# A change to a kernel

A Trainium2 kernel in raw Bass. Each change is traced through the code before it is run; then its result is given, and at the end why.

## The inputs

The reference program's inputs, by name, type and shape:

~~~text
x: float32 [32, 112, 256]
ctx_1024: float32 [32, 375, 256]
mask_BxS2_bk1: bool [32, 375]
L0_attn_q_a: float32 [16, 256, 64]
L0_attn_q_b: float32 [16, 64, 16]
L0_attn_k_a: float32 [16, 256, 64]
L0_attn_k_b: float32 [16, 64, 16]
L0_attn_v_w: float32 [256, 256]
L0_attn_v_b: float32 [256]
L0_attn_o_w: float32 [256, 256]
L0_attn_o_b: float32 [256]
L0_xattn_Wq: float32 [256, 512]
L0_xattn_Wkv: float32 [256, 1024]
L0_xattn_Wo: float32 [512, 256]
L0_xattn_ln_x_g: float32 [256]
L0_xattn_ln_x_b: float32 [256]
L0_xattn_ln_l_g: float32 [256]
L0_xattn_ln_l_b: float32 [256]
L0_xattn_ln_o_g: float32 [256]
L0_xattn_ln_o_b: float32 [256]
L0_ffn_router_w: float32 [256, 8]
L0_ffn_router_b: float32 [8]
L0_ffn_W1: float32 [8, 256, 128]
L0_ffn_b1: float32 [8, 128]
L0_ffn_W2: float32 [8, 128, 256]
L0_ffn_b2: float32 [8, 256]
L1_attn_W_DQ: float32 [256, 64]
L1_attn_W_UQ: float32 [64, 256]
L1_attn_W_QR: float32 [64, 128]
L1_attn_W_DKV: float32 [256, 64]
L1_attn_W_UK: float32 [64, 256]
L1_attn_W_UV: float32 [64, 256]
L1_attn_W_KR: float32 [256, 8]
L1_attn_W_O: float32 [256, 256]
L1_xattn_Wq: float32 [256, 256]
L1_xattn_Wk: float32 [256, 256]
L1_xattn_Wv: float32 [256, 256]
L1_xattn_Wo: float32 [256, 256]
L1_xattn_bo: float32 [256]
L1_ffn_wq: float32 [256, 256]
L1_ffn_wk: float32 [256, 256]
L1_ffn_wv: float32 [256, 256]
L1_ffn_wp: float32 [256, 256]
L1_ffn_wo: float32 [256, 256]
L1_ffn_ln1_g: float32 [256]
L1_ffn_ln1_b: float32 [256]
L1_ffn_ln2_g: float32 [256]
L1_ffn_ln2_b: float32 [256]
L1_ffn_sel_w: float32 [256, 32]
L1_ffn_keys: float32 [32, 256, 128]
L1_ffn_values: float32 [32, 128, 256]
~~~

## The kernel

This version passes the check below. Parts that the changes do not touch are left out, as marked.

~~~python
from contextlib import ExitStack
import numpy as np
import concourse.bass as bass
from concourse import mybir
F32 = mybir.dt.float32
U8 = mybir.dt.uint8
ACT = mybir.ActivationFunctionType
ALU = mybir.AluOpType
AX_X = mybir.AxisListType.X
P = 128
T = 112
D = 256
DC = D // P
H = 16
HD = D // H
SLOT = 32
HS = P // SLOT
HG = H // HS
# ... lines 19 to 22 left out
XH, XD = 8, 64
# ... lines 24 to 26 left out
RP = 2 * T - 1
RPW = RP + 1
EPS = 1e-5
# ... lines 30 to 77 left out
def bc(ap, axis, n):
    v = ap.unsqueeze(axis)
    shape = list(v.shape)
    shape[axis] = n
    return v.to_broadcast(shape)
class Chain:
    def __init__(self, eng, sem, once=None):
        self.eng, self.sem, self.once = eng, sem, once
# ... lines 86 to 101 left out
    def link(self, ins):
        self.eng.wait_ge(self.sem, self.inc(ins))
    def link_apart(self, ins):
        ins.then_inc(self.once, 1)
        self.eng.wait_ge(self.once, 1)
        self.eng.sem_clear(self.once)
def over(eng, n, body, chain=None):
# ... lines 109 to 125 left out
def at_least(eng, sem, n):
    if not isinstance(n, int) or n > 0:
        eng.wait_ge(sem, n)
# ... lines 129 to 150 left out
def decoder(nc, t):
    NB = t["x"].shape[0]
    whole = ExitStack()
    with whole:
        def allocators(stack, tag):
            def sb(name, shape, dt=F32):
                return stack.enter_context(nc.sbuf_tensor(f"{tag}_{name}", shape, dt))
            def psum(name, shape=(P, 512)):
                return stack.enter_context(nc.psum_tensor(f"{tag}_{name}", list(shape), F32))
# ... lines 160 to 165 left out
            def sem(name):
                sems.append(nc.alloc_semaphore(f"{tag}_{name}"))
                return sems[-1]
            return sb, psum, sem
        sb, _, _ = allocators(whole, "g")
        X = sb("residual", [P, NB, D])
        C = sb("constants", [P, CONST_W])
        half = sb("minus_half", [P, 4])
        def const(name, parts=P):
            at, width = CONST[name]
            return C[0:parts, at:at + width]
        G = dict(NB=NB, X=X, constants=C, const=const, half=half, alloc=allocators, t=t)
# ... lines 178 to 194 left out
def load_layer0(nc, G, stack, background):
    t, NB = G["t"], G["NB"]
    sb, _, sem = G["alloc"](stack, "w0")
    W = dict(wq=sb("wq", [P, DC, D]), wk=sb("wk", [P, DC, D]), wv=sb("wv", [P, DC, D]),
             wo=sb("wo", [P, HG, D]), vb=sb("vb", [P, D]),
             xq=sb("xq", [P, DC, 512]), xkv=sb("xkv", [P, DC, 1024]), xo=sb("xo", [P, 4, D]),
             lnx=sb("lnx", [P, 2, DC]), lnl=sb("lnl", [P, 2, DC]), lno=sb("lno", [P, 2, D]))
# ... lines 202 to 208 left out
    with ExitStack() as own:
        sbt, psum, sem = G["alloc"](own, "p0")
        low = {n: (sbt(f"{n}a", [P, H // 2, D]), sbt(f"{n}b", [P, H // 2, 2 * HD])) for n in ("q", "k")}
        bank = [psum(f"bank{i}") for i in range(4)]
# ... lines 213 to 265 left out
        def _(dve):
# ... lines 267 to 286 left out
def frames(eng, NB, body, chain=None, ahead=AHEAD, behind=BEHIND, turns=2):
# ... lines 288 to 304 left out
def attention(nc, G, stack, cfg):
    NB, const = G["NB"], G["const"]
    plan = cfg.plan
    U = plan.units
    sb, psum, sem = G["alloc"](stack, cfg.tag)
    scores = [psum("scores0"), psum("scores1")]
# ... lines 311 to 317 left out
    top, minus_top = sb("top", [P, 2, nh]), sb("minus_top", [P, 2, nh])
# ... lines 319 to 350 left out
    def _(sp):
        cfg.sync(sp)
    @block.gpsimd
    def _(pool):
        chain = Chain(pool, pool_chain)
# ... lines 356 to 361 left out
    def _(pe):
# ... lines 363 to 390 left out
    def _(act):
        cfg.act_start(act)
        def body(e, par):
            for s in range(U):
# ... lines 395 to 400 left out
                if unit(e, s, cfg.exp_lag):
# ... lines 402 to 407 left out
                    src = bounded[u % 2] if cfg.bounds else scores[u % 2]
                    for h in range(nh):
                        cols = slice(h * wk, (h + 1) * wk)
                        ins = nc.scalar.activation(probs[u % 2][0:T, cols], src[0:T, cols], ACT.Exp, scale=cfg.scale,
                                                   bias=minus_top[0:T, u % 2, h:h + 1],
# ... lines 413 to 423 left out
    def _(dve):
        chain = Chain(dve, dve_chain, once=dve_once)
# ... lines 426 to 450 left out
class Flow:
    def __init__(self, banks, steps, bankless=("stats", "scale", "scores", "bound", "exp"), ahead=AHEAD, behind=BEHIND, turns=2):
        self.banks, self.names, self.bankless = banks, [name for name, _ in steps], bankless
        self.ahead, self.behind, self.turns = ahead, behind, turns
        self.age = dict(steps)
        self.order = [name for name in self.names if name not in bankless]
        self.n = len(self.order)
    def spot_of(self, name, b):
        return self.order.index(name), b + self.age[name]
def stream(nc, G, stack, cfg):
    NB, plan = G["NB"], cfg.plan
    sb, psum, sem = G["alloc"](stack, cfg.tag)
    cfg.scores = psum("scores", (P, HS * 512))
# ... lines 464 to 471 left out
    def pieces(part, e, par, skip=None):
# ... lines 473 to 481 left out
    def _(sp):
        cfg.sync(sp)
    @block.gpsimd
    def _(pool):
# ... lines 486 to 488 left out
    def _(pe):
# ... lines 490 to 492 left out
    def _(act):
# ... lines 494 to 496 left out
    def _(dve):
        chain = Chain(dve, dve_chain, once=dve_once)
# ... lines 499 to 502 left out
        self.stats, self.mv = sb(f"stats{tag}", [P, 6]), sb(f"mv{tag}", [P, 2])
        self.var, self.rstd = sb(f"var{tag}", [P, 1]), sb(f"rstd{tag}", [P, 1])
        self.var_ready, self.rstd_ready = sem(f"var_ready{tag}"), sem(f"rstd_ready{tag}")
class Phase:
    pairs = False
    bounds = True
    scale = 1.0
# ... lines 510 to 512 left out
        self.nc, self.G, self.W = nc, G, W
        self.X, self.const = G["X"], G["const"]
        self.NB = G["NB"]
    def sync(self, sp):
        pass
    def pool_start(self, pool, chain):
        pass
# ... lines 520 to 525 left out
    def allocate_norm(self, sb, sem, tag=""):
        return Norm(sb, sem, tag)
    def norm_stats(self, n, src, chain):
        nc = self.nc
        chain.link_apart(nc.vector.bn_stats(n.stats[0:T, :], src))
        chain.link(nc.vector.bn_aggr(n.mv[0:T, :], n.stats[0:T, :]))
        nc.vector.tensor_scalar(n.var[0:T, :], n.mv[0:T, 1:2], EPS, None, ALU.add).then_inc(n.var_ready, 1)
    def norm_power(self, pool, n, b):
        pool.wait_ge(n.var_ready, b + 1)
        self.nc.gpsimd.tensor_tensor(n.rstd[0:T, :], n.var[0:T, :], self.G["half"][0:T, 0:1],
                                     ALU.pow).then_inc(n.rstd_ready, 1)
    def norm_scale(self, dve, n, b, dst, src):
        dve.wait_ge(n.rstd_ready, b + 1)
        return self.nc.vector.tensor_scalar(dst, src, n.mv[0:T, 0:1], n.rstd[0:T, :], ALU.subtract, ALU.mult)
    def end_pe(self, pe, name, b, par, c, e, wo):
        nc, ring = self.nc, self.ring
        bank = ring.claim(pe, c, e)
# ... lines 543 to 574 left out
    def ready(self, eng, name, b, claimed=None):
        c, body = self.plan.spot_of(name, b)
        if claimed is None or (claimed - c) % self.ring.size:
            self.ring.emptied(eng, c, body)
# ... lines 579 to 586 left out
        for _, name in last.values():
# ... lines 588 to 597 left out
        bank = self.ring.claim(pe, c, body)
# ... lines 599 to 603 left out
    def pe_columns(self, pe, c, body, w, xT, b, wait):
        bank = self.ring.claim(pe, c, body)
        if wait:
            self.ready(pe, wait, b, c)
        for g in range(DC):
            for f in range(DC):
                ins = self.nc.tensor.matmul(bank[:, g * T:(g + 1) * T], w[:, f, g * P:(g + 1) * P], xT[:, f, :],
                                            start=(f == 0), stop=(f == DC - 1))
        self.ring.filled(ins, c)
    def pe_rows(self, pe, c, body, xT, w, rows):
        bank = self.ring.claim(pe, c, body)
        for f in range(DC):
            ins = self.nc.tensor.matmul(bank[0:rows, 0:w.shape[2]], xT[:, f, :], w[:, f, :],
                                        start=(f == 0), stop=(f == DC - 1))
        self.ring.filled(ins, c)
    def copy_out(self, act, c, body, dst, src_of):
        bank = self.ring.take(act, c, body)
        self.ring.freed(self.nc.scalar.activation(dst, src_of(bank), ACT.Copy), c)
class CausalAttention(Phase):
    tag = "a0"
    width, ck, nt, heads = HS * T, T, HS, HS
    scale = HD ** -0.5
    def __init__(self, nc, G, W):
        super().__init__(nc, G, W)
        self.plan = Plan(4, ["xT"], {0: ["q"], 1: ["stats", "scale", "k"], 2: ["v", "project"], 3: ["spread", "xT"]},
                         late=["project"])
    def allocate(self, sb, sem):
        self.norm = self.allocate_norm(sb, sem)
        self.xn, self.xT = sb("xn", [P, D]), sb("xT", [P, DC, T])
# ... lines 633 to 635 left out
        self.xn_ready = sem("xn_ready")
# ... lines 637 to 649 left out
        W = self.W
        if name == "xT":
            self.pe_transpose(pe, name, b, c, body, self.xn, self.xn_ready, b + 1)
        elif name in ("q", "k"):
# ... lines 654 to 675 left out
    def dve(self, dve, name, b, par, c, body, chain):
        nc, ring, X = self.nc, self.ring, self.X
# ... lines 678 to 692 left out
class LatentAttention(Phase):
    tag = "x0"
    scale = XD ** -0.5 * XD ** -0.5
    def __init__(self, nc, G, W):
        super().__init__(nc, G, W)
        self.plan = Flow(4, [("spread", 3), ("heads0", 3), ("s0", 2), ("q", 1), ("heads1", 3), ("s1", 2), ("k0", 1),
# ... lines 699 to 702 left out
                         bankless=("stats", "again", "scale", "finish", "inverse", "s0", "s1", "s2", "s3"))
    def allocate(self, sb, sem):
        self.norm, self.norm2 = self.allocate_norm(sb, sem), self.allocate_norm(sb, sem, "2")
# ... lines 706 to 714 left out
        self.xn, self.ctx_n = sb("xn", [P, D]), sb("ctx_n", [P, CC, D])
# ... lines 716 to 720 left out
        self.top, self.minus_top = sb("top", [P, 2, 2]), sb("minus_top", [P, 2, 2])
# ... lines 722 to 728 left out
        self.xn_ready, self.ctx_ready = sem("xn_ready"), sem("ctx_ready")
        self.mask_used, self.set_up = sem("mask_used"), sem("set_up")
# ... lines 731 to 738 left out
    def pool_start(self, pool, chain):
        pool.memset(self.ones[:, :], 1.0).then_inc(self.ones_ready, 1)
        pool.wait_ge(self.ones_ready, 1)
        pool.memset(self.keep[:, S2:XK - 1], BIG).then_inc(self.set_up, 1)
        pool.memset(self.keep[:, XK - 1:XK], -BIG).then_inc(self.set_up, 1)
        pool.memset(self.kv[:, :, XK - 1:XK], 0.0).then_inc(self.set_up, 1)
    def pool(self, pool, name, b, par, chain):
        if name == "stats":
            self.norm_power(pool, self.norm, b)
            pool.wait_ge(self.cvar_ready, b + 1)
            self.nc.gpsimd.tensor_tensor(self.crstd[0:CK, :], self.cvar[0:CK, :], self.G["half"][0:CK, 0:CC],
                                         ALU.pow).then_inc(self.crstd_ready, 1)
# ... lines 751 to 754 left out
        elif name == "inverse":
            pool.wait_ge(self.inverse_ready, b + 1)
            self.reuse(pool, "spread", b)
            self.nc.gpsimd.tensor_tensor(self.inverse_wide[0:T, :, :], bc(self.inverse[0:T, :], 2, XD),
                                         self.ones[0:T, :].unsqueeze(2).to_broadcast([T, XH, XD]),
                                         ALU.mult).then_inc(self.wide_ready, 1)
    def pe(self, pe, name, b, par, c, body):
        nc, ring, W = self.nc, self.ring, self.W
# ... lines 763 to 780 left out
        elif name in ("k0", "k1", "k2", "k3"):
# ... lines 782 to 790 left out
        elif name in ("v0", "v1", "v2", "v3"):
# ... lines 792 to 797 left out
        elif name in ("s0", "s1", "s2", "s3"):
# ... lines 799 to 803 left out
            for i in range(2):
                half = slice(XD * i, XD * (i + 1))
# ... lines 806 to 817 left out
        elif name in ("heads0", "heads1"):
            bank = ring.claim(pe, c, body)
            half = int(name[5])
# ... lines 821 to 850 left out
    def act(self, act, name, b, par, c, body):
        nc, ring, W = self.nc, self.ring, self.W
        if name in ("ctx0", "ctx1"):
            f = int(name[3])
            bank = ring.take(act, c, body)
            ring.freed(nc.scalar.activation(self.kv[:, f, 0:S2], bank[:, 0:S2], ACT.Identity,
                                            bias=W["lnx"][:, 1, f:f + 1], scale=W["lnx"][:, 0, f:f + 1]), c)
        elif name == "lat":
            bank = ring.take(act, c, body)
            for f in range(DC):
                ins = nc.scalar.activation(self.kv[:, f, S2:S2 + T], bank[:, f * T:(f + 1) * T], ACT.Identity,
                                           bias=W["lnl"][:, 1, f:f + 1], scale=W["lnl"][:, 0, f:f + 1])
# ... lines 863 to 865 left out
        elif name in ("k0", "k1", "k2", "k3"):
            self.copy_out(act, c, body, self.k[par][:, int(name[1]), :], lambda bank: bank[:, 0:XK])
        elif name in ("v0", "v1", "v2", "v3"):
# ... lines 869 to 871 left out
        elif name in ("s0", "s1", "s2", "s3"):
            m = int(name[1])
            act.wait_ge(self.tops_ready, b * 4 + m + 1)
            for i in range(2):
# ... lines 876 to 878 left out
                nc.scalar.activation(self.probs[u % 4][0:T, :], self.held[m % 2][0:T, i, :], ACT.Exp, scale=self.scale,
                                     bias=self.minus_top[0:T, m % 2, i:i + 1],
# ... lines 881 to 888 left out
    def arrived(self, eng):
        eng.wait_ge(self.W["cross"]["loaded"], 16 * len(self.W["cross"]["loads"]))
    def pe_start(self, pe):
        self.arrived(pe)
    def act_start(self, act):
        self.arrived(act)
        act.wait_ge(self.set_up, 3)
    def dve_start(self, dve, chain):
        self.arrived(dve)
        dve.wait_ge(self.set_up, 3)
    def dve(self, dve, name, b, par, c, body, chain):
        nc, ring, X = self.nc, self.ring, self.X
        ctx = self.ctx[par]
        if name == "stats":
            self.norm_stats(self.norm, X[0:T, b, :], chain)
            dve.wait_ge(self.ctx_loaded[par], loads(b, par))
# ... lines 905 to 910 left out
            nc.vector.tensor_scalar(self.cvar[0:CK, :], self.cmv[0:CK, :, 1], EPS, None,
                                    ALU.add).then_inc(self.cvar_ready, 1)
        elif name in ("s0", "s1", "s2", "s3"):
            m = int(name[1])
            if m == 0:
                dve.wait_ge(self.mask_loaded[par], loads(b, par))
                nc.vector.tensor_scalar(self.keep[0:T, 0:S2], self.mask[par][0:T, :], 2 * BIG, -BIG,
                                        ALU.mult, ALU.add).then_inc(self.mask_used, 1)
# ... lines 919 to 922 left out
            nc.vector.scalar_tensor_tensor(
                self.held[m % 2][0:T, :, :],
                self.scores[0:T, 1024 * (m % 2):1024 * (m % 2 + 1)].rearrange("t (i c) -> t i c", c=512)[:, :, 0:XK], -BIG,
                bc(self.keep[0:T, :], 1, 2), ALU.max, ALU.min).then_inc(self.scores_free, 1)
            dve.wait_ge(self.scores_free, n + 1)
            chain.link(nc.vector.tensor_reduce(self.top[0:T, m % 2, :], self.held[m % 2][0:T, :, :], AX_X, ALU.max))
            nc.vector.tensor_scalar(self.minus_top[0:T, m % 2, :], self.top[0:T, m % 2, :], -self.scale, None,
                                    ALU.mult).then_inc(self.tops_ready, 1)
# ... lines 931 to 941 left out
        elif name == "scale":
            self.norm_scale(dve, self.norm2, b, self.xn[0:T, :], self.xn[0:T, :]).then_inc(self.xn_ready, 1)
# ... lines 944 to 947 left out
        elif name in ("heads0", "heads1"):
            half = int(name[5])
# ... lines 950 to 961 left out
        elif name == "finish":
            project, at = self.plan.spot_of("project", b)
            bank = ring.take(dve, project, at)
            dve.wait_ge(self.out_norm.rstd_ready, b + 1)
# ... lines 966 to 973 left out
def load_context(phase, sp, before_reuse, masks=None):
    ctx = phase.G["t"]["ctx_1024"]
    def load(b, par, before):
# ... lines 977 to 980 left out
        if masks is not None:
            sp.dma_start(phase.mask[par][0:T, :], masks[b].partition_broadcast(T)).then_inc(phase.mask_loaded[par], 16)
# ... lines 983 to 990 left out
def loads(b, par):
    if isinstance(b, int):
        return 16 * (b // 2 + 1)
    return (b - par) * 8 + 16
# ... lines 995 to 1001 left out
        bank = self.ring.claim(pe, c, body)
# ... lines 1003 to 1009 left out
        bank = self.ring.claim(pe, c, body)
# ... lines 1011 to 1016 left out
        bank = self.ring.claim(pe, c, body)
# ... lines 1018 to 1024 left out
        bank = self.ring.claim(pe, c, body)
# ... lines 1026 to 1038 left out
        bank = ring.take(dve, c, body)
# ... lines 1040 to 1045 left out
        bank = self.ring.take(dve, c, body)
        self.ring.freed(self.nc.vector.tensor_tensor(self.X[0:T, b, :], bank[0:T, 0:D], self.X[0:T, b, :], ALU.add), c)
class RotaryAttention(Streamed):
    tag = "a1"
    scale = 24 ** -0.5
    def __init__(self, nc, G, W):
        super().__init__(nc, G, W)
        self.plan = Flow(4, [("stats", 0), ("scores", 2), ("q", 1), ("turnk", 1), ("onT", 4), ("scale", 0), ("heads", 3),
                             ("bound", 2), ("kc", 1), ("xT", 0), ("turnq", 1), ("v", 1), ("c", 0), ("kr", 0), ("exp", 2),
                             ("project", 4), ("back", 3)])
    def allocate(self, sb, sem):
        self.norm = self.allocate_norm(sb, sem)
        self.allocate_end(sb, sem)
        self.xn, self.xT = sb("xn", [P, D]), sb("xT", [P, DC, T])
        self.c, self.kr, self.q_raw = sb("c", [P, T]), sb("kr", [P, T]), sb("q_raw", [P, HG, T])
        self.q_plain, self.q_turned = sb("q_plain", [P, HG, T]), sb("q_turned", [P, HG, T])
        self.kr_plain, self.kr_turned = sb("kr_plain", [P, T]), sb("kr_turned", [P, T])
        self.q = [sb(f"q{i}", [P, HG, T]) for i in range(2)]
        self.k = [sb(f"k{i}", [P, HG, T]) for i in range(2)]
# ... lines 1065 to 1071 stand in the diff
    def dve_start(self, dve, chain):
        for i in range(2):
            self.nc.vector.memset(self.v[i][:], 1.0).then_inc(self.set_up, 1)
# ... lines 1075 to 1084 stand in the diff
            pe.wait_ge(self.q_ready, b + 1)
            self.ready(pe, "kc", b)
            at_least(pe, self.clipped_ready, b)
            for g in range(HG):
                for a in range(HS):
                    slot = slice(SLOT * a, SLOT * (a + 1))
                    ins = nc.tensor.matmul(self.scores[0:T, 512 * a + g * T:512 * a + (g + 1) * T],
                                           self.k[par][slot, g, :], self.q[par][slot, g, :], start=True, stop=True)
            ins.then_inc(self.scored, 1)
        elif name == "xT":
            self.pe_transpose(pe, name, b, c, body, self.xn, self.xn_ready, b + 1)
        elif name in ("c", "kr"):
            bank = ring.claim(pe, c, body)
# ... lines 1098 to 1103 left out
        elif name in ("q", "kc"):
# ... lines 1105 to 1111 left out
        elif name in ("turnq", "turnk"):
            bank = ring.claim(pe, c, body)
            self.ready(pe, "q" if name == "turnq" else "kr", b)
            src = self.q_raw[:].rearrange("p g t -> p (g t)") if name == "turnq" else self.kr[:, :]
# ... lines 1116 to 1133 left out
    def act(self, act, name, b, par, c, body):
        if name == "xT":
            self.copy_out(act, c, body, self.xT[:].rearrange("p f t -> p (f t)"), lambda bank: bank[:, 0:DC * T])
        elif name in ("c", "kr"):
# ... lines 1138 to 1145 left out
        elif name == "exp":
            act.wait_ge(self.clipped_ready, b + 1)
            self.nc.scalar.activation(self.probsT[par][0:T, :, :], self.clipped[0:T, :, :], ACT.Exp,
                                      scale=self.scale).then_inc(self.exped, 1)
# ... lines 1150 to 1153 left out
    def dve(self, dve, name, b, par, c, body, chain):
        nc, ring, X, const = self.nc, self.ring, self.X, self.const
        if name == "stats":
            self.norm_stats(self.norm, X[0:T, b, :], chain)
        elif name == "scale":
            self.reuse(dve, "xT", b)
            self.norm_scale(dve, self.norm, b, self.xn[0:T, :], X[0:T, b, :]).then_inc(self.xn_ready, 1)
        elif name == "bound":
            dve.wait_ge(self.scored, b + 1)
            at_least(dve, self.exped, b)
            nc.vector.scalar_tensor_tensor(self.clipped[0:T, :, :],
                                           self.scores[0:T, :].rearrange("t (a c) -> t a c", c=512)[:, :, 0:HG * T], -80.0,
# ... lines 1166 to 1175 stand in the diff
            chain.link(nc.vector.tensor_tensor(self.kr_plain[:, :], self.kr[:, :], const("cosA"), ALU.mult))
            ring.freed(nc.vector.tensor_tensor(self.kr_turned[:, :], bank[:, 0:T], const("sinA"), ALU.mult), c)
            ring.emptied(dve, c, body)
            chain.link(nc.vector.tensor_tensor(self.kr_turned[:, :], self.kr_turned[:, :], self.kr_plain[:, :],
                                               ALU.add))
        elif name == "kc":
            bank = ring.take(dve, c, body)
            ring.freed(nc.vector.tensor_tensor(self.k[par][:], bank[:, 0:HG * T].rearrange("p (g t) -> p g t", g=HG),
                                               bc(self.kr_turned[:, :], 1, HG), ALU.add), c)
        elif name == "back":
            self.dve_back(dve, b, c, body, chain)
        elif name == "project":
            self.dve_project(dve, b, c, body)
class ContextAttention(Streamed):
    tag = "x1"
    scale = HD ** -0.5
    def __init__(self, nc, G, W):
        super().__init__(nc, G, W)
        self.plan = Flow(4, [("g0", 3), ("headsB", 5), ("back0", 5), ("tr0", 4), ("q", 1), ("k0", 1), ("g1", 3), ("k1", 1),
# ... lines 1195 to 1197 left out
                         bankless=("tr0", "tr1", "tr2", "g0", "g1", "g2", "g3", "rope", "stats", "scale"), ahead=8, behind=5, turns=3)
    def allocate(self, sb, sem):
        self.norm = self.allocate_norm(sb, sem)
        self.allocate_end(sb, sem)
        N = self.plan.turns
        self.ctx = [sb(f"ctx{i}", [P, CC, D]) for i in range(N)]
        self.ctxT = [sb(f"ctxT{i}", [P, DC, S2]) for i in range(N)]
        self.xn, self.xT = sb("xn", [P, D]), sb("xT", [P, DC, T])
# ... lines 1206 to 1209 left out
        self.top, self.top_wide = sb("top", [P, HG, HS]), sb("top_wide", [P, HG, P])
# ... lines 1211 to 1213 left out
        self.xn_ready, self.x_biased, self.turned, self.set_up = sem("xn_ready"), sem("x_biased"), sem("turned"), sem("set_up")
# ... lines 1215 to 1217 left out
    def sync(self, sp):
        NB, ctx = self.NB, self.G["t"]["ctx_1024"]
# ... lines 1220 to 1222 left out
        def place(b, par):
            sp.wait_ge(self.place_ready, b + 1)
            for half in range(2):
                for r in range(2):
                    for a in range(HS):
                        src = 64 * half + 8 * (HS * r + a)
                        dst = SLOT * a + 8 * half
                        sp.dma_start(self.slots[par][dst:dst + 8, r::2, :],
                                     self.kq[src:src + 8, :, :]).then_inc(self.slotted, 16)
        def body(e, par):
            N = self.plan.turns
# ... lines 1234 to 1240 left out
    def act_start(self, act):
        act.wait_ge(self.set_up, 3)
    def pe_start(self, pe):
        pe.wait_ge(self.set_up, 7)
    def dve_start(self, dve, chain):
        nc = self.nc
        for i in range(self.plan.turns):
            nc.vector.memset(self.v[i][:], 1.0).then_inc(self.set_up, 1)
        for i in range(self.plan.turns):
            nc.vector.tensor_copy(self.slots[i][:, :, 0:S2], bc(bc(self.const("row16"), 1, HG)[:, :, 0], 2, S2))
            nc.vector.memset(self.slots[i][:, :, S2:KQ], 0.0).then_inc(self.set_up, 1)
        nc.vector.memset(self.top_wide[:], 0.0).then_inc(self.set_up, 1)
        dve.wait_ge(self.set_up, 7)
# ... lines 1254 to 1262 left out
        nc, ring, W = self.nc, self.ring, self.W
# ... lines 1264 to 1292 left out
        elif name in ("ctx0", "ctx1"):
# ... lines 1294 to 1305 left out
        elif name in ("k0", "k1"):
# ... lines 1307 to 1314 left out
        elif name in ("v0", "v1", "v2"):
            i = int(name[1])
            self.pe_rows(pe, c, body, self.ctxT[par][:, :, i * CK:(i + 1) * CK], W["cv"], CK)
        elif name in ("headsA", "headsB"):
# ... lines 1319 to 1331 left out
        elif name in ("back0", "back1"):
# ... lines 1333 to 1349 left out
    def act(self, act, name, b, par, c, body):
# ... lines 1351 to 1357 left out
        elif name in ("k0", "k1"):
# ... lines 1359 to 1364 left out
        elif name in ("v0", "v1", "v2"):
            self.copy_out(act, c, body, self.v[par][0:CK, int(name[1]), :, 0:HD],
                          lambda bank: bank[0:CK, 0:D].rearrange("t (h d) -> t h d", h=H))
        elif name[0:2] == "tr":
# ... lines 1369 to 1372 left out
            self.nc.scalar.activation(self.probsT[0:CK, i, :, :],
                                      self.scores[0:CK, :].rearrange("t (a c) -> t a c", c=512)[:, :, 0:HG * T], ACT.Exp,
                                      scale=self.scale).then_inc(self.exped, 1)
        elif name in ("headsA", "headsB"):
# ... lines 1377 to 1381 left out
    def bank_free(self, pe, name, b):
# ... lines 1383 to 1389 left out
        else:
# ... lines 1391 to 1395 left out
            else:
                pe.wait_ge(self.maxed, (b + 1) * HG + i + 1)
    def dve(self, dve, name, b, par, c, body, chain):
        nc, ring, X, const = self.nc, self.ring, self.X, self.const
        if name == "stats":
            self.norm_stats(self.norm, X[0:T, b, :], chain)
        elif name == "scale":
            self.reuse(dve, "xT", b)
            self.norm_scale(dve, self.norm, b, self.xn[0:T, :], X[0:T, b, :]).then_inc(self.xn_ready, 1)
            nc.vector.tensor_tensor(X[0:T, b, :], X[0:T, b, :], self.W["cb"][0:T, :], ALU.add).then_inc(self.x_biased, 1)
        elif name in ("g0", "g1", "g2", "g3"):
            g = int(name[1])
            dve.wait_ge(self.scored, b * HG + g + 1)
# ... lines 1409 to 1411 left out
            if g == HG - 1:
                dve.wait_ge(self.maxed, b * HG + HG)
                self.reuse(dve, "put", b)
                wide = self.top_wide[0:T, :, :].rearrange("t g (a s) -> t g a s", s=SLOT)[:, :, :, HD]
                nc.vector.tensor_scalar(wide, self.top[0:T, :, :], -1.0, None, ALU.mult).then_inc(self.wide_ready, 1)
        elif name == "rope":
# ... lines 1418 to 1422 left out
            nc.vector.tensor_tensor(self.kq[:], self.kq[:], self.kq_part[:], ALU.add).then_inc(self.turned, 1)
# ... lines 1424 to 1428 left out
        elif name in ("back0", "back1"):
            k = int(name[4])
            bank = ring.take(dve, c, body)
            out = bank[0:T, 0:2 * P].rearrange("t (h s) -> t h s", s=SLOT)
            sums = self.head_sums[0:T, 8 * k:8 * (k + 1)]
            chain.link(nc.vector.reciprocal(sums, out[:, :, HD]))
            if k == 0:
                self.reuse(dve, "onT", b)
            ring.freed(nc.vector.tensor_tensor(self.normed[0:T, 8 * k:8 * (k + 1), :], out[:, :, 0:HD], bc(sums, 2, HD),
                                               ALU.mult), c)
        elif name == "project":
            dve.wait_ge(self.x_biased, b + 1)
            self.dve_project(dve, b, c, body)
class RelativeAttention(Streamed):
    tag = "r1"
# ... lines 1444 to 1471 stand in the diff
        def shift(b, par):
            for c in range(3):
                if c < 2:
                    sp.wait_ge(self.placed[c], b + 1)
                    sp.dma_start(self.scratch[par][c], self.by_position[0:T, c, :, :]).then_inc(self.written[c], 16)
                if c > 0:
                    sp.wait_ge(self.written[c - 1], b * 16 + 16)
# ... lines 1479 to 1516 stand in the diff
                        rows = slice(SLOT * j, SLOT * (j + 1))
                        at = 512 * j + (2 * f + p) * T
                        ins = nc.tensor.matmul(self.scores[0:T, at:at + T], self.q[par][rows, p, f, :], self.k[par][rows, f, :],
                                               start=True, stop=True)
            ins.then_inc(self.scored, 1)
        elif name in ("pos0", "pos1"):
# ... lines 1523 to 1529 stand in the diff
                for j in range(HS):
                    rows = slice(SLOT * j, SLOT * (j + 1))
                    at = 512 * j + p * RPW
                    ins = nc.tensor.matmul(self.scores[0:T, at:at + RPW], self.q[par][rows, p, f, :], W["pT"][rows, f, :],
                                           start=True, stop=True)
            ins.then_inc(self.filled[f], 1)
        elif name in ("f0", "f1", "f2", "f3"):
            j = int(name[1])
            bank = ring.claim(pe, c, body)
            pe.wait_ge(self.exped, b + 1)
            for i in range(4):
                ins = nc.tensor.transpose(bank[0:T, i * T:(i + 1) * T], self.probs[0:T, 4 * j + i, :],
                                          self.const("ident", T)[:, 0:T])
            ring.filled(ins, c)
        elif name == "heads":
            bank = ring.claim(pe, c, body)
            self.ready_all(pe, ("v", "f0", "f1", "f2", "f3"), b, c)
            for g in range(HG):
                for a in range(HS):
                    h = HS * g + a
                    j, i = (h % 8) // 2, 2 * (h // 8) + h % 2
                    ins = nc.tensor.matmul(bank[SLOT * a:SLOT * (a + 1), g * T:(g + 1) * T], self.v[par][0:T, h, :],
                                           self.probsT[0:T, j, i * T:(i + 1) * T], start=True, stop=True)
            ring.filled(ins, c)
        elif name == "back":
            self.pe_back(pe, b, c, body)
        elif name == "onT":
            self.pe_onT(pe, b, c, body)
        elif name == "project":
            self.pe_project(pe, b, c, body, W["ro"])
    def act(self, act, name, b, par, c, body):
        nc, ring = self.nc, self.ring
        if name == "xT":
# ... lines 1563 to 1569 stand in the diff
            self.copy_out(act, c, body, self.k[par][:].rearrange("p f t -> p (f t)"), lambda bank: bank[:, 0:DC * T])
# ... lines 1571 to 1578 stand in the diff
                                 self.scores[0:T, :].rearrange("t (j c) -> t j c", c=512)[:, :, 0:2 * RPW],
                                 ACT.Copy).then_inc(self.positioned[f], 1)
        elif name == "exp":
            act.wait_ge(self.lessened, b + 1)
            self.reuse(act, "f3", b)
            nc.scalar.activation(self.probs[0:T, :, :], self.biased[0:T, :, :], ACT.Exp, scale=self.scale).then_inc(self.exped, 1)
        elif name in ("f0", "f1", "f2", "f3"):
            j = int(name[1])
            if j == 0:
                self.reuse(act, "heads", b)
            self.copy_out(act, c, body, self.probsT[0:T, j, :], lambda bank: bank[0:T, 0:4 * T])
        elif name == "heads":
            self.act_heads(act, b, c, body)
        elif name == "onT":
            self.act_onT(act, b, c, body)
    def dve(self, dve, name, b, par, c, body, chain):
# ... lines 1595 to 1616 stand in the diff
                                    self.bias[par][0:T, :, :, :].rearrange("t f j k -> t j f k"), ALU.add).then_inc(self.added, 1)
        elif name == "top":
            dve.wait_ge(self.added, b + 1)
            nc.vector.tensor_reduce(self.tops[0:T, :], self.biased[0:T, :, :], AX_X, ALU.max).then_inc(self.topped, 1)
        elif name == "less":
            dve.wait_ge(self.topped, b + 1)
            nc.vector.tensor_tensor(self.biased[0:T, :, :], self.biased[0:T, :, :], bc(self.tops[0:T, :], 2, T),
                                    ALU.subtract).then_inc(self.lessened, 1)
        elif name == "back":
            self.dve_back(dve, b, c, body, chain)
        elif name == "project":
            bank = ring.take(dve, c, body)
            ring.freed(nc.vector.tensor_tensor(S[0:T, b, :], bank[0:T, 0:D], S[0:T, b, :], ALU.add), c)
def layer1_weights(nc, G, stack):
    t = G["t"]
    sb, _, sem = G["alloc"](stack, "w1")
    W = dict(ac=sb("ac", [P, DC, P]), akr=sb("akr", [P, DC, P]), aq=sb("aq", [P, H * SLOT]),
             akc=sb("akc", [P, H * SLOT]), av=sb("av", [P, D]), ao=sb("ao", [P, DC, D]),
             cq=sb("cq", [P, DC, D]), ck=sb("ck", [P, DC, D]), cv=sb("cv", [P, DC, D]), co=sb("co", [P, DC, D]), cb=sb("cb", [P, D]),
             rq=sb("rq", [P, DC, D]), rk=sb("rk", [P, DC, D]), rv=sb("rv", [P, DC, D]), ro=sb("ro", [P, DC, D]),
             rln=sb("rln", [P, 2, DC]), pT=sb("pT", [P, DC, RPW]), wp=sb("wp", [P, DC, D]))
    R = 64
    rows = lambda name: t[name].rearrange("(c p) n -> p c n", p=P)
    loads = [(W["ac"][:, :, 0:R], rows("L1_attn_W_DQ")), (W["ac"][:, :, R:2 * R], rows("L1_attn_W_DKV")),
# ... lines 1641 to 1644 left out
    heads = lambda tile, a, b: tile[a:b, :].rearrange("p (h s) -> p h s", s=SLOT)
# ... lines 1646 to 1650 left out
    for name, source in (("cq", "x_qT"), ("ck", "x_kT")):
        for f in range(DC):
            for c in range(DC):
                for half in range(2):
                    at = c * P + 64 * half
                    src = t[source][f * P:(f + 1) * P, c * P:(c + 1) * P].rearrange("p (h i d) -> p h i d", i=2, d=8)
# ... lines 1657 to 1659 left out
    return W, dict(loads=loads + slots, zero=[W[n] for n in ("akr", "aq", "akc", "av")],
                   zeroed=sem("zeroed"), loaded=sem("loaded"))
def finish_layer1(nc, G, W, ahead):
    with ExitStack() as own:
        _, psum, sem = G["alloc"](own, "p1")
# ... lines 1665 to 1669 left out
        def _(pe):
            pe.wait_ge(ahead["loaded"], 16 * len(ahead["loads"]))
# ... lines 1672 to 1677 left out
        def _(dve):
# ... lines 1679 to 1684 left out
def expert_weights(nc, G, stack, layer):
    t = G["t"]
    E = (8, 32)[layer]
    sb, _, sem = G["alloc"](stack, f"e{layer}")
    M = dict(layer=layer, E=E, up=sb("up", [P, DC, E, P]), down=sb("down", [P, E, D]), route=sb("route", [P, DC, E]))
# ... lines 1690 to 1692 left out
        M.update(b1=sb("b1", [P, E]), b2=sb("b2", [E, D]), rb=sb("rb", [P, E]))
# ... lines 1694 to 1702 left out
    M["groups"] = [dict(loads=some(a, a + 4), loaded=sem(f"loaded{a}")) for a in range(0, E, 4)]
    M["small"] = dict(loads=small, loaded=sem("small"))
    everything = dict(loads=small + some(0, E), zero=[], loaded=sem("everything"))
# ... lines 1706 to 1710 left out
def experts(nc, G, M):
    layer, E = M["layer"], M["E"]
    K = (2, 4)[layer]
    NB, X, const = G["NB"], G["X"], G["const"]
    SRC = (X, G.get("S2"))[layer]
    Q = 4
    NC = NB // Q
    with ExitStack() as stack:
# ... lines 1719 to 1725 left out
        stats, mv = sb("stats", [P, Q, 6]), sb("mv", [P, Q, 2])
        var, rstd = sb("var", [P, Q]), sb("rstd", [P, Q])
        xn = sb("xn", [P, Q, D])
        xT = [sb(f"xT{i}", [P, DC, Q * T]) for i in range(2)]
# ... lines 1730 to 1732 left out
        more, equal, run, again = sb("more", [P, Q, E]), sb("equal", [P, Q, E]), sb("run", [P, Q, E]), sb("again", [P, Q, E])
        gate = [sb(f"gate{i}", [P, Q, E]) for i in range(2)]
        gatesT = sb("gatesT", [P, Q * T])
        var_ready, rstd_ready, xn_ready = sem("var_ready"), sem("rstd_ready"), sem("xn_ready")
        logits_ready, score_ready, gate_ready = sem("logits_ready"), sem("score_ready"), sem("gate_ready")
        hidden_full, hidden_ready = sem("hidden_full"), sem("hidden_ready")
        out_full, added = sem("out_full"), sem("added")
# ... lines 1740 to 1763 left out
        def _(sp):
            if layer == 1:
                for part in [M["small"]] + M["groups"]:
                    for dst, src in part["loads"]:
                        sp.dma_start(dst, src).then_inc(part["loaded"], 16)
                for c in range(NC):
                    sp.wait_ge(added, (c + 1) * E * Q)
                    sp.dma_start(G["t"]["out"].rearrange("b t d -> t b d")[:, c * Q:(c + 1) * Q, :],
                                 X[0:T, c * Q:(c + 1) * Q, :]).then_inc(stored, 16)
                sp.wait_ge(stored, 16 * NC)
        def arrived(eng, part):
            eng.wait_ge(part["loaded"], 16 * len(part["loads"]))
# ... lines 1776 to 1778 left out
        def _(pool):
# ... lines 1780 to 1782 left out
            def piece(name, c, par):
                if name == "stats":
                    pool.wait_ge(var_ready, c + 1)
                    nc.gpsimd.tensor_tensor(rstd[0:T, :], var[0:T, :], G["half"][0:T, 0:Q],
                                            ALU.pow).then_inc(rstd_ready, 1)
            driver(pool, piece, lambda c, par, e: None)
        @block.tensor
        def _(pe):
            small_arrived(pe)
            def piece(name, c, par):
                if name in ("xT0", "xT1"):
                    f = int(name[2])
                    bank = ring.claim(pe, *spot(name, c))
                    pe.wait_ge(xn_ready, c + 1)
# ... lines 1797 to 1858 left out
        def _(act):
            small_arrived(act)
            def piece(name, c, par):
                if name in ("xT0", "xT1"):
# ... lines 1863 to 1866 left out
                    else:
                        ins = nc.scalar.activation(xT[par][:, f, :], bank[:, 0:Q * T], ACT.Identity,
                                                   bias=M["ln"][:, 1, f:f + 1], scale=M["ln"][:, 0, f:f + 1])
# ... lines 1870 to 1883 left out
            def work(c, par, e):
                def hide(e):
# ... lines 1886 to 1888 left out
                    if layer == 0:
                        ins = nc.scalar.activation(hidden[e % 2][:, :], hidden_bank[e % 2][:, 0:Q * T], ACT.Gelu,
                                                   bias=M["b1"][:, e:e + 1])
# ... lines 1892 to 1900 left out
        def _(dve):
# ... lines 1902 to 1919 left out
            def piece(name, c, par):
                if name == "stats":
# ... lines 1922 to 1927 left out
                    nc.vector.tensor_scalar(var[0:T, :], mv[0:T, :, 1], EPS, None, ALU.add).then_inc(var_ready, 1)
                elif name == "scale":
                    dve.wait_ge(rstd_ready, c + 1)
# ... lines 1931 to 1933 left out
                    ins.then_inc(xn_ready, 1)
# ... lines 1935 to 2017 left out
~~~

## The check

Each version is built for the chip and then run in the instruction-level simulator with its race detector on. The run must end, and the outputs must be finite and agree with the reference within bounds. A version can fail by a data race, a semaphore race, a deadlock, NaN or inf, wrong values, a read of memory that it has not written, or a refusal by the build. The simulator fills memory that was never written with NaN and refuses most reads of bytes that still belong to an earlier tile. The race detector takes semaphore waits and drains, with what follows from them, as order. Queue order serves between TensorE's matmuls and transposes, except in the row-tile case below; on another engine it does not order a compute instruction's write after an earlier compute instruction's read, whatever the distance. It also counts as data races, when nothing orders them, two engines on one PSUM bank and 32-partition quadrant, reads included; two matmuls from different row tiles of one tiling mode into one bank and quadrant; and two Pool instructions in which different Q7 cores both read or both write the same 16 partitions, the cores being counted from each operand's start partition. A wait on an engine's compute instruction covers its earlier compute instructions. Most reads of SBUF or PSUM bytes last written under another tensor's name are refused, padding included.

## Change 1, to the kernel above

~~~diff
--- before.py
+++ after.py
@@ -1065,7 +1065,7 @@
         self.v = [sb(f"v{i}", [P, H, SLOT]) for i in range(2)]
         self.clipped = sb("clipped", [P, HS, HG * T])
         self.probsT = [sb(f"probsT{i}", [P, HS, HG * T]) for i in range(2)]
-        self.xn_ready, self.plain_ready, self.q_ready = sem("xn_ready"), sem("plain_ready"), sem("q_ready")
+        self.xn_ready, self.q_ready = sem("xn_ready"), sem("q_ready")
         self.set_up, self.scored, self.clipped_ready, self.exped = sem("set_up"), sem("scored"), sem("clipped_ready"), sem("exped")
     def act_start(self, act):
         act.wait_ge(self.set_up, 2)
@@ -1075,10 +1075,6 @@
     def pool(self, pool, name, b, par, chain):
         if name == "stats":
             self.norm_power(pool, self.norm, b)
-        elif name == "q":
-            self.ready(pool, "q", b)
-            self.nc.gpsimd.tensor_tensor(self.q_plain[:], self.q_raw[:], bc(self.const("cosA"), 1, HG),
-                                         ALU.mult).then_inc(self.plain_ready, 1)
     def pe(self, pe, name, b, par, c, body):
         nc, ring, W = self.nc, self.ring, self.W
         if name == "scores":
@@ -1166,10 +1162,10 @@
                                            bc(const("keep1T", T), 1, HS), ALU.max, ALU.min).then_inc(self.clipped_ready, 1)
         elif name == "turnq":
             bank = ring.take(dve, c, body)
+            chain.link(nc.vector.tensor_tensor(self.q_plain[:], self.q_raw[:], bc(const("cosA"), 1, HG), ALU.mult))
             ring.freed(nc.vector.tensor_tensor(self.q_turned[:], bank[:, 0:HG * T].rearrange("p (g t) -> p g t", g=HG),
                                                bc(const("sinA"), 1, HG), ALU.mult), c)
             ring.emptied(dve, c, body)
-            dve.wait_ge(self.plain_ready, b + 1)
             nc.vector.tensor_tensor(self.q[par][:], self.q_turned[:], self.q_plain[:], ALU.add).then_inc(self.q_ready, 1)
         elif name == "turnk":
             bank = ring.take(dve, c, body)
@@ -1444,28 +1440,33 @@
     scale = HD ** -0.5
     def __init__(self, nc, G, W):
         super().__init__(nc, G, W)
-        self.plan = Flow(4, [("stats", 0), ("q", 1), ("scores", 2), ("k", 1), ("again", 0), ("f0", 3), ("f1", 3), ("pos0", 1),
-                             ("top", 2), ("f2", 3), ("f3", 3), ("scale", 0), ("heads", 3), ("v", 1), ("onT", 4), ("pos1", 1),
-                             ("less", 2), ("back", 3), ("exp", 2), ("project", 4), ("xT", 0)],
-                         bankless=("stats", "again", "scale", "scores", "top", "less", "exp", "pos0", "pos1"))
+        self.plan = Flow(4, [("stats", 0), ("q", 1), ("f0", 4), ("add", 3), ("scores", 3), ("f1", 4), ("f2", 4), ("f3", 4), ("k", 1),
+                             ("scale", 0), ("onT", 5), ("copy0", 1), ("pos0", 1), ("heads", 4), ("top", 3), ("xT", 0),
+                             ("again", 0), ("v", 1), ("less", 3), ("copy1", 1), ("pos1", 1), ("exp", 3), ("back", 4),
+                             ("project", 5)],
+                         bankless=("stats", "scale", "again", "scores", "add", "top", "less", "exp", "pos0", "pos1", "copy0", "copy1"),
+                         ahead=8, behind=5, turns=3)
     def allocate(self, sb, sem):
         self.allocate_end(sb, sem)
-        self.norm, self.norm2 = self.allocate_norm(sb, sem), self.allocate_norm(sb, sem, "2")
-        self.xn, self.xT = sb("xn", [P, D]), sb("xT", [P, DC, T])
-        self.q = [sb(f"q{i}", [P, 2, DC, T]) for i in range(2)]
-        self.k = [sb(f"k{i}", [P, DC, T]) for i in range(2)]
-        self.v = [sb(f"v{i}", [P, H, SLOT]) for i in range(2)]
+        N = self.plan.turns
+        self.norm = self.allocate_norm(sb, sem)
+        self.square, self.eps, self.rstd2 = sb("square", [P, 1]), sb("eps", [P, 1]), sb("rstd2", [P, 1])
+        self.eps_set, self.powered, self.rstd2_ready = sem("eps_set"), sem("powered"), sem("rstd2_ready")
+        self.xn, self.xT = sb("xn", [P, D]), [sb(f"xT{i}", [P, DC, T]) for i in range(N)]
+        self.q = [sb(f"q{i}", [P, 2, DC, T]) for i in range(N)]
+        self.k = [sb(f"k{i}", [P, DC, T]) for i in range(N)]
+        self.v = [sb(f"v{i}", [P, H, SLOT]) for i in range(N)]
         self.by_position = sb("by_position", [P, 2, 8, RPW])
-        self.bias = [sb(f"bias{i}", [P, 2, 4, 2 * T]) for i in range(2)]
+        self.bias = [sb(f"bias{i}", [P, 2, 4, 2 * T]) for i in range(N)]
         self.biased, self.probs = sb("biased", [P, H, T]), sb("probs", [P, H, T])
         self.tops = sb("tops", [P, H])
         self.probsT = sb("probsT", [P, 4, 4 * T])
-        self.scratch = [[self.nc.dram_tensor(f"by_position_{i}_{c}", [T, 8, RPW], F32).ap() for c in range(2)] for i in range(2)]
+        self.scratch = [[self.nc.dram_tensor(f"by_position_{i}_{c}", [T, 8, RPW], F32).ap() for c in range(2)] for i in range(N)]
         self.positioned = [sem(f"positioned{c}") for c in range(2)]
         self.filled = [sem(f"filled{c}") for c in range(2)]
         self.placed = [sem(f"placed{c}") for c in range(2)]
         self.written = [sem(f"written{c}") for c in range(2)]
-        self.bias_loaded = [[sem(f"bias_loaded{i}_{c}") for c in range(2)] for i in range(2)]
+        self.bias_loaded = [sem(f"bias_loaded{c}") for c in range(2)]
         self.xn_ready, self.set_up, self.scored, self.added = sem("xn_ready"), sem("set_up"), sem("scored"), sem("added")
         self.topped, self.lessened, self.exped = sem("topped"), sem("lessened"), sem("exped")
     def sync(self, sp):
@@ -1479,38 +1480,54 @@
                     s = self.scratch[par][c - 1]
                     src = bass.AP(s.tensor, s.offset + T - 1, [(8 * RPW - 1, T), (RPW, 8), (1, T)])
                     sp.dma_start(self.bias[par][0:T, c - 1, :, :].rearrange("t j (p k) -> t (j p) k", k=T),
-                                 src).then_inc(self.bias_loaded[par][c - 1], 16)
-        shift(0, 0)
-        shift(1, 1)
-        with sp.Fori(0, (self.NB - 2) // 2) as it:
-            shift(it * 2 + 2, 0)
-            shift(it * 2 + 3, 1)
+                                 src).then_inc(self.bias_loaded[c - 1], 16)
+        N = self.plan.turns
+        for b in range(self.NB % N):
+            shift(b, b)
+        with sp.Fori(0, self.NB // N) as it:
+            for k in range(N):
+                shift(it * N + (self.NB % N + k), (self.NB + k) % N)
     def act_start(self, act):
-        act.wait_ge(self.set_up, 2)
+        act.wait_ge(self.set_up, self.plan.turns)
+    def pool_start(self, pool, chain):
+        pool.memset(self.eps[:], EPS).then_inc(self.eps_set, 1)
     def dve_start(self, dve, chain):
-        for i in range(2):
+        for i in range(self.plan.turns):
             self.nc.vector.memset(self.v[i][:], 1.0).then_inc(self.set_up, 1)
     def pool(self, pool, name, b, par, chain):
+        n, gp = self.norm, self.nc.gpsimd
         if name == "stats":
-            self.norm_power(pool, self.norm, b)
-        elif name == "again":
-            self.norm_power(pool, self.norm2, b)
-        elif name in ("pos0", "pos1"):
-            c = int(name[3])
+            self.norm_power(pool, n, b)
+            if isinstance(b, int) and b == 0:
+                pool.wait_ge(self.eps_set, 1)
+            pool.wait_ge(n.rstd_ready, b + 1)
+            gp.tensor_tensor(self.square[0:T, :], n.rstd[0:T, :], n.rstd[0:T, :], ALU.mult).then_inc(self.powered, 1)
+            pool.wait_ge(self.powered, b * 3 + 1)
+            gp.tensor_tensor(self.square[0:T, :], self.square[0:T, :], n.mv[0:T, 1:2], ALU.mult).then_inc(self.powered, 1)
+            pool.wait_ge(self.powered, b * 3 + 2)
+            gp.tensor_tensor(self.square[0:T, :], self.square[0:T, :], self.eps[0:T, :], ALU.add).then_inc(self.powered, 1)
+            pool.wait_ge(self.powered, b * 3 + 3)
+            gp.tensor_tensor(self.rstd2[0:T, :], self.square[0:T, :], self.G["half"][0:T, 0:1],
+                             ALU.pow).then_inc(self.rstd2_ready, 1)
+        elif name in ("copy0", "copy1"):
+            c = int(name[4])
             pool.wait_ge(self.positioned[c], b + 1)
-            at_least(pool, self.added, b - 1)
+            if c == 0:
+                at_least(pool, self.added, b - 2)
+            at_least(pool, self.bias_loaded[c], b * 16)
             pool.sem_inc(self.placed[c], 1)
     def pe(self, pe, name, b, par, c, body):
         nc, ring, W = self.nc, self.ring, self.W
         if name == "xT":
             self.pe_transpose(pe, name, b, c, body, self.xn, self.xn_ready, b + 1)
         elif name in ("q", "k"):
-            self.pe_columns(pe, c, body, W["r" + name], self.xT, b, "xT" if name == "q" else None)
+            self.pe_columns(pe, c, body, W["r" + name], self.xT[par], b, "xT" if name == "q" else None)
         elif name == "v":
-            self.pe_rows(pe, c, body, self.xT, W["rv"], T)
+            self.pe_rows(pe, c, body, self.xT[par], W["rv"], T)
         elif name == "scores":
             self.ready(pe, "k", b)
-            pe.wait_ge(self.positioned[1], b + 1)
+            pe.wait_ge(self.positioned[1], b + 2 if not isinstance(b, int) else min(b + 2, self.NB))
+            at_least(pe, self.added, b)
             for f in range(DC):
                 for p in range(2):
                     for j in range(HS):
@@ -1523,7 +1540,7 @@
             f = int(name[3])
             if f == 0:
                 self.ready(pe, "q", b)
-                at_least(pe, self.added, b)
+                at_least(pe, self.added, b - 1)
             else:
                 pe.wait_ge(self.positioned[0], b + 1)
             for p in range(2):
@@ -1563,7 +1580,7 @@
             ln = self.W["rln"]
             bank = ring.take(act, c, body)
             for f in range(DC):
-                ins = nc.scalar.activation(self.xT[:, f, :], bank[:, f * T:(f + 1) * T], ACT.Identity,
+                ins = nc.scalar.activation(self.xT[par][:, f, :], bank[:, f * T:(f + 1) * T], ACT.Identity,
                                            bias=ln[:, 1, f:f + 1], scale=ln[:, 0, f:f + 1])
             ring.freed(ins, c)
         elif name == "k":
@@ -1571,8 +1588,8 @@
         elif name == "v":
             self.copy_out(act, c, body, self.v[par][0:T, :, 0:HD],
                           lambda bank: bank[0:T, 0:D].rearrange("t (h d) -> t h d", h=H))
-        elif name in ("pos0", "pos1"):
-            f = int(name[3])
+        elif name in ("copy0", "copy1"):
+            f = int(name[4])
             act.wait_ge(self.filled[f], b + 1)
             at_least(act, self.written[f], b * 16)
             nc.scalar.activation(self.by_position[0:T, f, :, :].rearrange("t (j p) r -> t j (p r)", p=2),
@@ -1595,22 +1612,22 @@
         nc, ring, X, S = self.nc, self.ring, self.X, self.G["S2"]
         if name == "stats":
             self.norm_stats(self.norm, X[0:T, b, :], chain)
+        elif name == "scale":
+            chain.link(self.norm_scale(dve, self.norm, b, S[0:T, b, :], X[0:T, b, :]))
         elif name == "again":
-            chain.link_apart(self.norm_scale(dve, self.norm, b, S[0:T, b, :], X[0:T, b, :]))
-            self.norm_stats(self.norm2, S[0:T, b, :], chain)
-        elif name == "scale":
             self.reuse(dve, "xT", b)
-            self.norm_scale(dve, self.norm2, b, self.xn[0:T, :], S[0:T, b, :]).then_inc(self.xn_ready, 1)
+            dve.wait_ge(self.rstd2_ready, b + 1)
+            nc.vector.tensor_scalar(self.xn[0:T, :], S[0:T, b, :], self.rstd2[0:T, :], None, ALU.mult).then_inc(self.xn_ready, 1)
         elif name == "q":
             bank = ring.take(dve, c, body)
             for p in range(2):
                 ins = nc.vector.tensor_scalar(self.q[par][:, p, :, :].rearrange("p f t -> p (f t)"), bank[:, 0:DC * T],
                                               self.const("parity")[:, p:p + 1], None, ALU.mult)
             ring.freed(ins, c)
-        elif name == "scores":
+        elif name == "add":
             dve.wait_ge(self.scored, b + 1)
             for f in range(2):
-                dve.wait_ge(self.bias_loaded[par][f], loads(b, par))
+                dve.wait_ge(self.bias_loaded[f], b * 16 + 16)
             at_least(dve, self.exped, b)
             nc.vector.tensor_tensor(self.biased[0:T, :, :].rearrange("t (j f p) k -> t j f (p k)", j=4, f=2),
                                     self.scores[0:T, :].rearrange("t (j c) -> t j c", c=512)[:, :, 0:4 * T].rearrange("t j (f k) -> t j f k", f=2),
~~~

### Trace

1. The diff, in order.
- Rotary `allocate`: semaphore `plain_ready` goes.
- Rotary `pool`: the `q_plain` product leaves Pool.
- Rotary `turnq`: DVE computes `q_plain` from `q_raw`, linked; the wait on `plain_ready` goes.
- Relative plan: new ages, pieces `add`, `copy0`, `copy1`, `turns=3`, `ahead=8`, `behind=5`.
- `allocate`: three copies of `xT`, `q`, `k`, `v`, `bias`, `scratch`; `square`, `eps`, `rstd2` and three semaphores; `norm2` goes; `bias_loaded` loses its parity index.
- `sync`: loop by threes. `act_start` and `dve_start`: 3. `pool_start`: memset of `eps`.
- `pool`: `rstd2` chain; `copy0`/`copy1` gates.
- `pe`: `xT[par]`; `scores` waits `positioned[1]` at b+2 and `added` at b; `pos0` waits `added` at b-1.
- `act`: `xT[par]`; the PSUM copies move to `copy0`/`copy1`.
- `dve`: `scale` writes S, `again` writes `xn`, `add` replaces `scores`.

2. Rotary. Is `q_raw` written before DVE reads it? `ring.take` waits for the `turnq` matmul, whose PE side did `self.ready(pe, "q" ...)`, so ACT's copy is complete. Is the write of `q_plain` after the previous sum's read? `chain.link` in `turnk` or in the next `stats` follows that sum on DVE and covers it. The new read precedes `ring.freed` and the `q_ready` increment. ACT's next copy into `q_raw` takes the bank of PE's next `q`, ahead of which PE's `scores` waits for `q_ready`; a wait on either signal covers the read.

3. Second norm. S=(x-mean)*rstd has mean 0 and variance var*rstd², so `rstd2` = (var*rstd²+eps)^-0.5 is the right factor. Pool steps wait at `powered` 3b+1, 3b+2, 3b+3: for b=0, 1, 2, 3; for b=1, 4, 5, 6. `eps` is waited for at integer b=0, which ahead=8 suggests is peeled; the driver is left out. Does `square` or `rstd2` get overwritten early? Pool for b+1 waits `var_ready` b+2, issued on DVE after `again` b waited `rstd2_ready` b+1 and read it. `mv` is protected by the same wait. S is linked before `again` reads it. GpSimd operands are all SBUF.

4. Shared `bias_loaded[c]`. Can two DMAs be in flight on one semaphore, the hazard in the Trainium skill's DMA page? Pool raises `placed[c]` for b only after `bias_loaded[c]` >= 16b, and SP issues load b after `placed`. With b=0, 1, 2 the floors are 0, 16, 32: one load in flight. The same gate orders reuse of `scratch[par]`. For bias slot b%3, `copy0` waits `added` >= b-2: at b=3, one add is complete, the one that read slot 0. Closed. `by_position` keeps its `written[f]` wait.

5. Three-copy buffers. q(3) is written on DVE in body 4, after `add` 0 waited `scored` in body 3. k(3) on ACT follows exp(0), whose `lessened` follows `added` and `scored`. v(3) in body 4 comes after ACT took heads(0) in the same body. xT(3) in body 3 comes after ACT took v(0) in body 1. `add` waits `exped` b before overwriting `biased`. These hold.

6. Deadlock. In body e PE `xT` e waits for DVE `again` e; the earlier DVE pieces need PE `q` and `scores`, both earlier on PE. ACT `copy0` e-1 waits for PE `pos0` e-1, behind PE `q`, `f*`, `scores`, `k`, `onT`, none of which needs a later ACT piece. Pool's `copy0` e-1 needs `added` e-3, reached in body e-1. No cycle shows. The ring keeps 12 banked names on 4 banks.

7. PSUM `scores`, middle trip, body 6. PE order: `scores` 3, then `pos0` 5, then `pos1` 5. `scores` 3 waits `positioned[1]` >= 5, so copies 0 to 4 are complete, and `added` >= 3. `pos0` 5 waits `added` >= 4, so add 3 has read its scores. `pos1` waits `positioned[0]`. Correct. Last: `scores` NB-1 waits min(NB+1, NB)=NB, reachable.

8. First trips, same buffer. `scores` has age 3, positions age 1. Body 1: `pos0` 0, then `pos1` 0; ACT runs `copy1` 0, reading `self.scores[0:T, :]`. Body 2: unit -1 of `scores` does not exist, so the wait on `positioned[1]` is not issued. `pos0` 1 has `self.ready(pe, "q", b)` and `at_least(pe, self.added, b - 1)`, which at b=1 is n=0 and emits nothing. It then writes `at = 512 * j + p * RPW` for j=0..3, the four banks `copy1` 0 reads. In the old plan `scores` 0 stood in body 2 before `pos0` 1 and waited `positioned[1]` >= 1.

9. Does some other wait cover it? PE in body 2 before `pos0` 1 runs `q` 1 and `k` 1. `q` claims bank index 0, last freed by ACT `xT` 1 (index 8) in body 1, which is before `copy1` 0 in ACT's order. `k` (index 5) uses bank 1, whose last real user is `v` 0 (index 9), also before `copy1`. `ready` q leads to DVE `q` 1, which waits only on PE. DVE `stats`, `scale`, `again` and Pool's chain do not wait for `copy1` 0 ahead of `q` 1. PE body 1 ends with `pos1` 0, which waits `positioned[0]` >= 1, not [1]. Handling of skipped ring pieces is left out and could add an ACT signal, but no printed line does so.

10. Is the overlap real? Both engines touch one PSUM bank and quadrant; the Trainium skill's PSUM page says this collides in hardware and must be semaphore-guarded per bank and quadrant. The check counts it as a race. By body 3 `scores` 0 waits `positioned[1]` >= 2 and the hole is gone.

11. Space: growth is about 1792 (`xT`) + 1792 (`q`) + 896 (`k`) + 2048 (`v`) + 7168 (`bias`) = 13696 bytes, plus a few small tiles; the constants' width is not printed, so the total cannot be formed.

12. Weighing: the norm, DMA and steady-state orders close. What remains is `pos0` 1 on PE against `copy1` 0 on ACT in the pipeline's fill, unordered by any printed line. The forecast is a data race on the scores banks, with some doubt from the ring's skip handling.

Verdict before the run: it fails with a data race (chance of passing: 27 in 100).

### Result

The version failed with a data race.

~~~text
PsumBankConflict: PSUM bank conflict (core 0): PE WRITE(r1_scores) and the earlier Activation READ(r1_scores) both use PSUM bank 0, partitions 0-31, and nothing orders them: the earlier instruction is Activation instruction #2640 and engine PE is only synchronized with Activation instructions through #2639.
Prior Instruction I-13430 : ACT Activation wait:S[r1_filled1]>=1 out=[dt.float32@r1_by_position_set+1792:[[3584, 112], [1, 1792]]] in=[dt.float32@r1_scores_set:[[2048, 112], [512, 4], [1, 448]], 0, 1, 0] func=ActivationFunctionType.Copy  update:S[r1_positioned1]++1
Current Instruction I-12061 :  PE Matmult wait:S[r1_ring_free0]>=7 out=[dt.float32@r1_scores_set:[[2048, 112], [1, 224]]] in=[dt.float32@w1_pT_set:[[448, 32], [1, 224]], dt.float32@r1_q1_set:[[448, 32], [1, 112]]] start_tensor_calc=True stop_tensor_calc=True tile_size=(32, 128) tile_position=(0, 0) 
~~~

## Trying a fix

Steps 8 to 10 found this fault. PE's `r1_scores` matmul, writing bank 0 in partitions 0-31, is `pos0` for b=1; Activation #2640, which increments `r1_positioned1`, is `copy1` for b=0. `pos0` must itself wait for `positioned[1]` to reach b.

~~~diff
--- before.py
+++ after.py
@@ -1542,4 +1542,5 @@
                 self.ready(pe, "q", b)
                 at_least(pe, self.added, b - 1)
+                at_least(pe, self.positioned[1], b)
             else:
                 pe.wait_ge(self.positioned[0], b + 1)
~~~

At b=1 the new wait asks for one `copy1`, exactly the read that was unordered. At b=0 none is emitted. Later, `scores` b-2 already waits for the same count, so steady state keeps its order. `copy1` b-1 depends on `pos1` b-1, which PE has already issued, so no cycle appears. The remaining risk is a fault hidden behind this one in the left-out ring driver or in the three-copy reuse; the printed orders close. Chance of passing: 85 in 100.

The patched version passed the check.

The run confirms that one added wait clears the race and that no later fault in the check was hidden behind it; the patched version was not run on a chip. The patch cures the fault. It adds order at b=1; from b=2 on, `scores` of b-2 has already waited for the same count. It gives up the overlap of `pos0` 1 with `copy1` 0, which was the fault, and no part of the change.

## Why change 1 failed

The rule that decides the case is the check's: two engines on one PSUM bank and quadrant need an order between them. The Trainium skill's PSUM page agrees: TensorE writing while ScalarE reads there raises `PSUM_COLLISION` and spoils data, so a chip is exposed too; not run there. Before the change, `scores` of b=0 stood ahead of `pos0` of b=1 on PE and supplied that order.

The trace in hindsight. The forecast before the first run was right. Steps 8 and 9 decided it: the missing `scores` piece in body 2, `at_least` with n=0, and ring waits that reach ACT only before `copy1` 0. Step 7 rightly closed body 6.

The doubt about skipped ring pieces in step 9 is settled by the failing run: they gave PE no signal that covers the read. Steps 2, 3, 6 and 9 leaned on left-out driver or ring lines; the pass of the patched version supports the closures of steps 2, 3 and 6 in the simulator.

To carry over. When a pipeline plan changes the ages of pieces that share a PSUM buffer, trace the fill trips, where the older piece is absent: a wait that lives only in that piece does not yet protect the younger one.
